# A change to a kernel

A Trainium2 kernel in Tile. Each change is traced through the code before it is run; then its result is given, and at the end why.

## The inputs

From the reference program:

~~~python
kernel_name = 'mk_conv_attn_hybrid_d4_conv_nchw128_0f295e'
~~~

The reference program's inputs, by name, type and shape:

~~~text
x: float32 [16, 128, 28, 28]
L0_conv_W: float32 [128, 128, 3, 3]
L1_conv_w1: float32 [128, 128, 3, 3]
L1_conv_w2: float32 [128, 128, 3, 3]
L1_conv_gamma1: float32 [128]
L1_conv_beta1: float32 [128]
L1_conv_mean1: float32 [128]
L1_conv_var1: float32 [128]
L1_conv_gamma2: float32 [128]
L1_conv_beta2: float32 [128]
L1_conv_mean2: float32 [128]
L1_conv_var2: float32 [128]
L2_attn_W: float32 [128, 128]
L2_attn_v: float32 [128]
L2_ffn_router_w: float32 [128, 8]
L2_ffn_router_b: float32 [8]
L2_ffn_expert_w: float32 [8, 128, 128]
L2_ffn_expert_b: float32 [8, 128]
L3_attn_W: float32 [384, 128]
L3_attn_b: float32 [384]
L3_ffn_sigma: float32 [16]
L3_ffn_phi: float32 [4096, 16]
L3_ffn_M_u: float32 [4, 3, 128, 128]
L3_ffn_M_phi_plus: float32 [4, 16, 128, 128]
L3_ffn_M_phi_minus: float32 [4, 16, 128, 128]
L3_ffn_log_weights: float32 [4]
L3_ffn_gumbel: float32 [4]
~~~

## The kernel

This version passes the check below. Parts that the changes do not touch are left out, as marked.

~~~python
from contextlib import ExitStack
import concourse.bass as bass
import concourse.tile as tile
from concourse import bass_isa, mybir
from concourse._compat import with_exitstack
from concourse.masks import make_identity
F32 = mybir.dt.float32
U8 = mybir.dt.uint8
AF = mybir.ActivationFunctionType
ALU = mybir.AluOpType
AX = mybir.AxisListType
PSUM = bass.MemoryType.PSUM
B, C, HW = 16, 128, 28
T = HW * HW
P = 128
PR, PC = 2 * HW + 4, HW + 2
OR = 2 * HW + 2
ROWS = [0, 14, 29, 43]
NCK = 14 * HW
TAPS = [(dy, dx) for dy in range(3) for dx in range(3)]
ACT_TAPS = [0, 2, 6, 8]
MAX_TAPS = [(1,), (3, 4), (5, 7)]
KINDS = [("a", 0), ("m", (1,)), ("a", 2), ("m", (3, 4)), ("a", 6), ("m", (5, 7)), ("a", 8)]
# ... lines 24 to 31 stand in the diff
NS = 4
NAR = 3
class Steps:
    def __init__(self, *gens):
        self.gens = [g for g in gens if g is not None]
    def step(self, n=1):
        while n and self.gens:
            try:
                next(self.gens[0])
                n -= 1
            except StopIteration:
                self.gens.pop(0)
    def drain(self):
        while self.gens:
            self.step()
def bc(ap, axis, n):
    ap = ap.unsqueeze(axis)
    return ap.to_broadcast([n if i == axis else s for i, s in enumerate(ap.shape)])
def rows_of(ap, n):
    return ap.unsqueeze(0).to_broadcast([n, ap.shape[0]])
@with_exitstack
def kernel_body(ctx: ExitStack, tc: tile.TileContext, a: dict, out: bass.AP):
    nc = tc.nc
    keep = ctx.enter_context(tc.tile_pool(name="keep", bufs=1))
    ident = keep.tile([P, P], F32, name="ident")
    make_identity(nc, ident)
    ones = keep.tile([P, P], F32, name="ones")
    nc.vector.memset(ones, 1.0)
    mhalf = keep.tile([P, NK], F32, name="mhalf")
    nc.vector.memset(mhalf, -0.5)
    levels = keep.tile([P, B, T], U8, name="levels")
    conv_layers(tc, a, levels, ident, ones, mhalf)
    token_layers(tc, a, out, levels, ident, ones, mhalf)
def rsqrt(nc, out, x, eps, mhalf):
    nc.vector.tensor_scalar(out, x, eps, None, ALU.add)
    nc.gpsimd.tensor_tensor(out, out, mhalf, ALU.pow)
@with_exitstack
def conv_layers(ctx, tc, a, levels, ident, ones, mhalf):
    nc = tc.nc
    const = ctx.enter_context(tc.tile_pool(name="a_const", bufs=1))
    xpool = ctx.enter_context(tc.tile_pool(name="a_x", bufs=2))
    small = ctx.enter_context(tc.tile_pool(name="a_small", bufs=2))
    abspool = ctx.enter_context(tc.tile_pool(name="a_abs", bufs=8))
    maxpool = ctx.enter_context(tc.tile_pool(name="a_max", bufs=8))
    ypool = ctx.enter_context(tc.tile_pool(name="a_y", bufs=3))
    psacc = ctx.enter_context(tc.tile_pool(name="a_acc", bufs=1, space=PSUM))
    psm = ctx.enter_context(tc.tile_pool(name="a_psm", bufs=4, space=PSUM))
    NP = B // 2
    def load_x(p):
        x = xpool.tile([P, 2, T], F32, tag="x", name=f"x{p}")
# ... lines 82 to 84 left out
    w0 = const.tile([P, 9, P], F32, name="w0")
    nc.scalar.dma_start(w0, a["L0_conv_W"])
    wq = {}
    for name in ("L1_conv_w1", "L1_conv_w2"):
        wq[name] = const.tile([P, 9, P], F32, name=name)
        nc.scalar.dma_start(wq[name], a[name])
    bnp = const.tile([P, 8], F32, name="bnp")
    for i, name in enumerate(("gamma1", "beta1", "mean1", "var1", "gamma2", "beta2", "mean2", "var2")):
        nc.sync.dma_start(bnp[:, i : i + 1], a["L1_conv_" + name].unsqueeze(1))
    sel = {}
    for name, factor in (("a", -1.0), ("m", -2.0)):
        sel[name] = const.tile([P, 63], F32, name="sel_" + name)
        nc.vector.memset(sel[name], 0.0)
        nc.vector.memset(sel[name][:, 31:32], factor)
    grp = const.tile([P, P], F32, name="grp")
    nc.gpsimd.memset(grp, 0.25)
    g3 = grp.rearrange("p (g c) -> p g c", c=4)
    nc.gpsimd.affine_select(out=g3, in_=g3, pattern=[[-4, 32], [0, 4]], base=0, channel_multiplier=1,
                            compare_op=ALU.is_ge, fill=0.0)
    nc.gpsimd.affine_select(out=g3, in_=g3, pattern=[[4, 32], [0, 4]], base=3, channel_multiplier=-1,
                            compare_op=ALU.is_ge, fill=0.0)
    pads = [const.tile([P, PR, PC], F32, name=f"pad{i}") for i in range(2)]
    x1p = const.tile([P, PR, PC], F32, name="x1p")
    q1p = const.tile([P, PR, PC], F32, name="q1p")
    for t in (*pads, x1p, q1p):
        nc.vector.memset(t, 0.0)
    nw0 = const.tile([P, 9, P], F32, name="nw0")
    nc.scalar.mul(nw0, w0, -1.0)
    wsum = const.tile([P, P], F32, name="wsum")
    flat = [k for ks in MAX_TAPS for k in ks]
    nc.vector.tensor_tensor(wsum, w0[:, flat[0], :], w0[:, flat[1], :], ALU.add)
    for k in flat[2:]:
        nc.vector.tensor_tensor(wsum, wsum, w0[:, k, :], ALU.add)
    sw_ps = psm.tile([P, 512], F32, tag="psm", name="sw_ps")
    nc.tensor.matmul(sw_ps[:, :1], wsum, ones[:, :1], start=True, stop=True)
    sw = const.tile([P, 1], F32, name="sw")
    nc.vector.tensor_copy(sw, sw_ps[:, :1])
    def quantized_weights():
        for name, w in wq.items():
            nc.scalar.activation(w, w, AF.Tanh)
            mx = small.tile([P, 1], F32, tag="mx", name="mx_" + name)
            nc.vector.tensor_reduce(mx, w.rearrange("p k f -> p (k f)"), AX.X, ALU.max, apply_absolute_value=True)
# ... lines 127 to 137 left out
    def norms():
        for i, unit in ((0, NLEV), (1, NLEV * NLEV)):
# ... lines 140 to 143 left out
            bias = const.tile([P, 1], F32, name=f"bias{i}")
# ... lines 145 to 151 left out
    def group_norm(p):
        x, pad = xs[p], pads[p % 2]
        stats = small.tile([P, 2, 2, 6], F32, tag="stats", name=f"stats{p}")
        mv = small.tile([P, 2, 2], F32, tag="mv", name=f"mv{p}")
        for im in range(2):
            for h in range(2):
                nc.vector.bn_stats(stats[:, im, h, :], x[:, im, h * NCK : (h + 1) * NCK])
            nc.vector.bn_aggr(mv[:, im, :], stats[:, im])
        yield
        ps = psm.tile([P, 512], F32, tag="psm", name=f"gm_ps{p}")
        nc.tensor.matmul(ps[:, :2], grp, mv[:, :, 0], start=True, stop=True)
        gm = small.tile([P, 2], F32, tag="gm", name=f"gm{p}")
        nc.vector.tensor_copy(gm, ps[:, :2])
        dev = small.tile([P, 2], F32, tag="dev", name=f"dev{p}")
        nc.vector.tensor_tensor(dev, mv[:, :, 0], gm, ALU.subtract)
        nc.vector.tensor_tensor(dev, dev, dev, ALU.mult)
        nc.vector.tensor_tensor(dev, dev, mv[:, :, 1], ALU.add)
        yield
        ps = psm.tile([P, 512], F32, tag="psm", name=f"gv_ps{p}")
        nc.tensor.matmul(ps[:, :2], grp, dev, start=True, stop=True)
        rstd = small.tile([P, 2], F32, tag="rstd", name=f"rstd{p}")
        rsqrt(nc, rstd, ps[:, :2], 1e-5, mhalf[:, :2])
        yield
        for im in range(2):
            nc.vector.tensor_scalar(
                inner(pad, im), x[:, im, :].rearrange("p (h w) -> p h w", w=HW),
                gm[:, im : im + 1], rstd[:, im : im + 1], ALU.subtract, ALU.mult,
            )
            yield
    def window(t, tap, row, n):
        dy, dx = TAPS[tap]
        return t[:, row + dy : row + dy + n, dx : dx + HW]
    def l1_distances(p, background):
        pad = pads[p % 2]
        accs = [psacc.tile([P, 512], F32, tag=f"acc{c}", name=f"acc{p}_{c}") for c in range(4)]
        for i, k in enumerate(flat):
            for c in range(4):
                nc.tensor.matmul(accs[c][:, :NCK], ones, window(pad, k, ROWS[c], 14), start=i == 0, stop=False)
        for m in range(32):
            for kind, taps in KINDS:
                made = []
                for j in range(4):
                    f = 32 * j + m
                    if kind == "a":
                        d = abspool.tile([P, OR, HW], F32, tag="abs", name=f"abs{p}_{f}_{taps}")
                        nc.scalar.activation(d, window(pad, taps, 0, OR), AF.Abs, bias=nw0[:, taps, f : f + 1])
                    else:
                        d = maxpool.tile([P, OR, HW], F32, tag="max", name=f"max{p}_{f}_{taps[0]}")
                        nc.vector.tensor_scalar(d, window(pad, taps[0], 0, OR), w0[:, taps[0], f : f + 1], None, ALU.max)
                        for k in taps[1:]:
                            nc.vector.scalar_tensor_tensor(
                                d, window(pad, k, 0, OR), w0[:, k, f : f + 1], d, ALU.max, ALU.add)
                    made.append(d)
# ... lines 205 to 213 left out
                background.step()
        background.drain()
        for c in range(4):
            im, r = divmod(ROWS[c], 29)
            nc.vector.scalar_tensor_tensor(
                inner(x1p, im)[:, r : r + 14, :], accs[c][:, :NCK].rearrange("p (h w) -> p h w", w=HW), sw,
                xs[p][:, im, r * HW : r * HW + NCK].rearrange("p (h w) -> p h w", w=HW), ALU.add, ALU.add,
            )
    def conv(src, w, c):
        ps = psm.tile([P, 512], F32, tag="psm", name="conv_ps")
        for i, k in enumerate(CONV_TAPS):
            nc.tensor.matmul(ps[:, :NCK], w[:, k, :], window(src, k, ROWS[c], 14),
                             start=i == 0, stop=i == len(CONV_TAPS) - 1)
        return ps
    def quantized_convs(p):
        for c in range(4):
            im, r = divmod(ROWS[c], 29)
            ps = conv(x1p, wq["L1_conv_w1"], c)
            y = ypool.tile([P, 14, HW], F32, tag="y", name=f"y1_{p}_{c}")
            yf = y.rearrange("p h w -> p (h w)")
            nc.scalar.activation(yf, ps[:, :NCK], AF.Relu, bias=bn[0][1], scale=bn[0][0])
            nc.vector.tensor_scalar(yf, yf, 1.0, NLEV, ALU.min, ALU.mult)
            nc.vector.tensor_scalar(inner(q1p, im)[:, r : r + 14, :], y, MAGIC, MAGIC, ALU.add, ALU.subtract)
            yield
        for c in range(4):
            im, r = divmod(ROWS[c], 29)
            ps = conv(q1p, wq["L1_conv_w2"], c)
            y = ypool.tile([P, 14, HW], F32, tag="y", name=f"y2_{p}_{c}")
            yf = y.rearrange("p h w -> p (h w)")
            nc.scalar.activation(yf, ps[:, :NCK], AF.Identity, bias=bn[1][1], scale=bn[1][0])
            nc.vector.tensor_tensor(y, y, inner(x1p, im)[:, r : r + 14, :], ALU.add)
            nc.vector.tensor_scalar(yf, yf, 0.0, 1.0, ALU.max, ALU.min)
            nc.vector.tensor_scalar(yf, yf, NLEV, MAGIC, ALU.mult, ALU.add)
            nc.vector.tensor_scalar(levels[:, 2 * p + im, r * HW : r * HW + NCK], yf, MAGIC, None, ALU.subtract)
            yield
    Steps(group_norm(0)).drain()
    for p in range(NP):
        if p + 1 < NP:
            xs[p + 1] = load_x(p + 1)
        l1_distances(p, Steps(
            *((quantized_weights(), norms()) if p == 0 else (quantized_convs(p - 1),)),
# ... lines 255 to 260 stand in the diff
    const = ctx.enter_context(tc.tile_pool(name="b_const", bufs=1))
# ... lines 262 to 268 stand in the diff
        return psm.tile([P, 512], F32, tag="psm", name=name)
    def load(name, shape, src, eng=None):
        t = const.tile(shape, F32, name=name)
        (eng or nc.sync).dma_start(t, src)
        return t
    wa = load("wa", [P, P], a["L2_attn_W"])
    vz = const.tile([P, 63], F32, name="vz")
# ... lines 276 to 282 stand in the diff
    for i in range(NT):
        nc.sync.dma_start(eb[NE * i : NE * i + NE, i, :], a["L2_ffn_expert_b"])
    wqkv = load("wqkv", [P, 3 * P], a["L3_attn_W"])
    bqk = const.tile([P, 2], F32, name="bqk")
    for i in range(2):
# ... lines 288 to 316 stand in the diff
    m_ar = const.tile([P, NAR, P], F32, name="m_ar")
    mask = const.tile([P, TH], F32, name="mask")
    def spectral_weights():
        lw = two.tile([P, NS], F32, tag="lw", name="lw")
        nc.sync.dma_start(lw, rows_of(a["L3_ffn_log_weights"], P))
        gu = two.tile([P, NS], F32, tag="gu", name="gu")
        nc.sync.dma_start(gu, rows_of(a["L3_ffn_gumbel"], P))
        sg = const.tile([P, NK], F32, name="sg")
        nc.sync.dma_start(sg, rows_of(a["L3_ffn_sigma"], P))
        quarter = const.tile([P, NK], F32, name="quarter")
        nc.vector.memset(quarter, 0.25)
        nc.gpsimd.tensor_tensor(sg, sg, quarter, ALU.pow)
        nc.vector.tensor_tensor(lw, lw, gu, ALU.add)
        s1 = two.tile([P, 1], F32, tag="s1", name="s1")
        nc.vector.tensor_reduce(s1, lw, AX.X, ALU.max)
        nc.vector.tensor_scalar(lw, lw, s1, None, ALU.subtract)
        nc.scalar.activation(lw, lw, AF.Exp)
        nc.vector.tensor_reduce(s1, lw, AX.X, ALU.add)
        nc.vector.reciprocal(s1, s1)
        soft = const.tile([P, NS], F32, name="soft")
        nc.vector.tensor_scalar(soft, lw, s1, None, ALU.mult)
        yield
        hard = const.tile([P, NS], F32, name="hard")
        nc.vector.tensor_reduce(s1, soft, AX.X, ALU.max)
        nc.vector.tensor_scalar(hard, soft, s1, None, ALU.is_equal)
        nc.vector.tensor_tensor(hard, hard, falling[:, :NS], ALU.mult)
        nc.vector.tensor_reduce(s1, hard, AX.X, ALU.max)
        nc.vector.tensor_scalar(hard, hard, s1, None, ALU.is_equal)
        w = const.tile([P, NS], F32, name="mix")
        nc.vector.tensor_tensor(w, hard, soft, ALU.subtract)
        nc.vector.tensor_tensor(w, w, soft, ALU.add)
        nc.vector.tensor_scalar(mask, ones[:, :1].to_broadcast([P, TH]), hard[:, 0:1], None, ALU.mult)
        for i in range(1, NS):
            nc.vector.tensor_scalar(mask[:, : TH >> i], mask[:, : TH >> i], hard[:, i : i + 1], None, ALU.add)
        yield
        def mixed(dst, src):
            nc.vector.tensor_scalar(dst, src[:, 0], w[:, 0:1], None, ALU.mult)
# ... lines 354 to 367 stand in the diff
                got.append(t)
            me, mo = m_even[:, k : k + 2, :], m_odd[:, k : k + 2, :]
            mixed(me, got[0])
            mixed(mo, got[1])
            yield
            s = bc(sg[:, k : k + 2], 2, P)
            dif = got[0][:, 0]
            nc.vector.tensor_tensor(dif, me, mo, ALU.subtract)
            nc.vector.tensor_tensor(me, me, mo, ALU.add)
# ... lines 377 to 492 stand in the diff
            n = min(3, NT - i0)
# ... lines 494 to 505 stand in the diff
                                               ALU.mult, ALU.add)
# ... lines 507 to 542 stand in the diff
                nc.vector.scalar_tensor_tensor(cur, pick, -2.0, cur, ALU.mult, ALU.add)
            picks.append(pick)
            yield
        nc.vector.tensor_tensor(den, den, r1, ALU.add)
# ... lines 547 to 656 stand in the diff
                s = 2 + par - j
                nc.tensor.matmul(acc[par][:, :TH], m_ar[:, j, :], ut[:, s : s + 2 * TH - 1 : 2],
                                 start=j == 0, stop=False)
            yield
        jobs = [(k, odd, par) for k in range(NK) for odd in range(2) for par in range(2)]
        def mix(job, u):
            k, odd, par = job
            to = par ^ odd
# ... lines 665 to 688 stand in the diff
            nc.vector.tensor_tensor(s, s, tt[:, par : par + 2 * TH - 1 : 2], ALU.add)
        nc.sync.dma_start(out[b], y)
        yield
    Steps(head(0)).drain()
    for b in range(B):
        prev = b - 1
        scores(
            b,
            Steps(attend(prev) if b else None),
            Steps(
                *((experts(prev), linear_attention(prev), spectral(prev)) if b else (spectral_weights(), bands())),
                head(b + 1) if b + 1 < B else None,
# ... lines 701 to 703 left out
def _laid_out(inputs):
    import numpy as np
    got = {k: np.asarray(v) for k, v in inputs.items()}
    got["x"] = got["x"].reshape(B, C, T)
    for name in ("L0_conv_W", "L1_conv_w1", "L1_conv_w2"):
        got[name] = got[name].transpose(1, 2, 3, 0).reshape(P, 9, P)
    got["L2_attn_W"] = got["L2_attn_W"].T
    got["L3_attn_W"] = got["L3_attn_W"].T
    phi = got["L3_ffn_phi"][:T].reshape(TH, 2, NK).transpose(1, 2, 0).reshape(2 * NK, TH)
    got["L3_ffn_phi"] = np.concatenate([np.zeros((2 * NK, HB - 1), phi.dtype), phi], axis=1)
    return {k: np.ascontiguousarray(v) for k, v in got.items()}
def kernel(**inputs):
    import concourse.bacc as _bacc
    from concourse.bass_utils import run_bass_kernel_spmd as _run
# ... lines 718 to 724 left out
    out = nc.dram_tensor("out_0_dram", (B, C, T), F32, kind="ExternalOutput").ap()
# ... lines 726 to 729 left out
~~~

## The check

Each version is built for the chip and then run in the instruction-level simulator with its race detector on. The run must end, and the outputs must be finite and agree with the reference within bounds. A version can fail by a data race, a semaphore race, a deadlock, NaN or inf, wrong values, a read of memory that it has not written, or a refusal by the build. The simulator fills memory that was never written with NaN and refuses most reads of bytes that still belong to an earlier tile. Tile gives a tile its slot at its first write; tiles of one tag take their slots in the order in which the code first writes them, while other ready work may be reordered; a deadlock over slots is found when the kernel is built.

## Change 1, to the kernel above

~~~diff
--- before.py
+++ after.py
@@ -24,8 +24,11 @@
 CONV_TAPS = [1, 2, 3, 4, 5, 6, 7]
 MAGIC = 12582912.0
 NLEV = 15.0
-TB, NT = 112, 7
-HB, NH = 98, 4
+TB, NT, Q = 112, 7, 28
+TW = NT * P
+HB = 98
+WIN = T // 2 + 2
+SPAN = T // 2 + TB
 TH = T // 2
 NE = 8
 NK = 16
@@ -255,6 +258,12 @@
             group_norm(p + 1) if p + 1 < NP else None,
         ))
     Steps(quantized_convs(NP - 1)).drain()
+def blk(ap, i):
+    return ap[:, i * P : (i + 1) * P]
+def cols(ap, lo, n):
+    return ap[:, lo // Q * 32 : (lo + n) // Q * 32].rearrange("p (n c) -> p n c", c=32)[:, :, :Q]
+def in_rows(ap):
+    return ap.rearrange("p (n c) -> p n c", c=Q)
 @with_exitstack
 def token_layers(ctx, tc, a, out, levels, ident, ones, mhalf):
     nc = tc.nc
@@ -262,7 +271,8 @@
     one = ctx.enter_context(tc.tile_pool(name="b_one", bufs=1))
     two = ctx.enter_context(tc.tile_pool(name="b_two", bufs=2))
     three = ctx.enter_context(tc.tile_pool(name="b_three", bufs=3))
-    pss = ctx.enter_context(tc.tile_pool(name="b_pss", bufs=1, space=PSUM))
+    ring = ctx.enter_context(tc.tile_pool(name="b_ring", bufs=4))
+    pss = ctx.enter_context(tc.tile_pool(name="b_pss", bufs=2, space=PSUM))
     psacc = ctx.enter_context(tc.tile_pool(name="b_psacc", bufs=2, space=PSUM))
     psm = ctx.enter_context(tc.tile_pool(name="b_psm", bufs=4, space=PSUM))
     def ps(name):
@@ -276,7 +286,7 @@
     nc.vector.memset(vz, 0.0)
     nc.sync.dma_start(vz[:, 31:32], a["L2_attn_v"].unsqueeze(1))
     rw = load("rw", [P, NE], a["L2_ffn_router_w"])
-    rb = load("rb", [TB, NE], rows_of(a["L2_ffn_router_b"], TB))
+    rb = load("rb", [P, NE], rows_of(a["L2_ffn_router_b"], P))
     ew = load("ew", [P, NE, P], a["L2_ffn_expert_w"].rearrange("e d c -> d e c"))
     eb = const.tile([P, NT, P], F32, name="eb")
     nc.vector.memset(eb, 0.0)
@@ -288,29 +298,54 @@
         nc.sync.dma_start(bqk[:, i : i + 1], a["L3_attn_b"][i * P : (i + 1) * P].unsqueeze(1))
     bqk1 = const.tile([P, 2], F32, name="bqk1")
     nc.vector.tensor_scalar(bqk1, bqk, 1.0, None, ALU.add)
-    bv = load("bv", [TB, P], rows_of(a["L3_attn_b"][2 * P : 3 * P], TB))
-    causal = const.tile([TB, TB], F32, name="causal")
+    bv = load("bv", [P, P], rows_of(a["L3_attn_b"][2 * P : 3 * P], P))
+    causal = const.tile([P, P], F32, name="causal")
     nc.gpsimd.memset(causal, 1.0)
-    nc.gpsimd.affine_select(out=causal, in_=causal, pattern=[[1, TB]], base=0, channel_multiplier=-1,
+    nc.gpsimd.affine_select(out=causal, in_=causal, pattern=[[1, P]], base=0, channel_multiplier=-1,
                             compare_op=ALU.is_ge, fill=0.0)
     falling = const.tile([P, NE], F32, name="falling")
     for e in range(NE):
         nc.vector.memset(falling[:, e : e + 1], float(NE - e))
-    band = const.tile([HB, 2 * NK, TH], F32, name="band")
-    flip = const.tile([HB, HB], F32, name="flip")
+    picks_tokens = const.tile([P, TB], F32, name="picks_tokens")
+    nc.vector.tensor_copy(picks_tokens.rearrange("p (q c) -> p q c", c=Q),
+                          ident.rearrange("p (q c) -> p q c", c=32)[:, :, :Q])
+    held = const.tile([P, 1], F32, name="held")
+    nc.vector.tensor_reduce(held, picks_tokens, AX.X, ALU.add)
+    nowhere = const.tile([P, 1], F32, name="nowhere")
+    nc.vector.tensor_scalar(nowhere, held, 1.0, 1e30, ALU.subtract, ALU.mult)
+    nc.vector.tensor_scalar(bv, bv, held, None, ALU.mult)
+    near = const.tile([P, SPAN], F32, name="near")
+    far = ring.tile([P, SPAN], F32, tag="th", name="far")
+    nc.gpsimd.memset(near, 0.0)
+    nc.gpsimd.memset(far, 0.0)
+    for q in range(4):
+        rows = slice(32 * q, 32 * q + 32)
+        for t, sign, base, op, fill in (
+            (near, 1, 0, ALU.not_equal, 0.5), (near, -1, 1, ALU.is_gt, 1.0),
+            (far, 1, -T // 2, ALU.not_equal, 0.5), (far, 1, -T // 2, ALU.is_ge, 1.0),
+        ):
+            nc.gpsimd.affine_select(out=t[rows], in_=t[rows], pattern=[[sign, SPAN]], base=base - sign * Q * q,
+                                    channel_multiplier=-sign, compare_op=op, fill=fill)
+    nc.vector.tensor_tensor(near, near, far, ALU.mult)
+    nc.vector.tensor_scalar(near, near, held, None, ALU.mult)
+    band = const.tile([P, 2 * NK, TH], F32, name="band")
+    flip = const.tile([P, P], F32, name="flip")
     nc.gpsimd.memset(flip, 0.0)
-    nc.gpsimd.affine_select(out=flip, in_=flip, pattern=[[1, HB]], base=1 - HB, channel_multiplier=1,
+    nc.gpsimd.affine_select(out=flip, in_=flip, pattern=[[1, P]], base=1 - P, channel_multiplier=1,
                             compare_op=ALU.not_equal, fill=1.0)
     def bands():
         phi = a["L3_ffn_phi"]
         row = phi.shape[1]
+        low = P - HB
         for r in range(0, 2 * NK, 2):
-            t = two.tile([HB, 2, TH], F32, tag="mload", name=f"band_in{r}")
-            nc.sync.dma_start(t, bass.AP(phi.tensor, r * row, [[1, HB], [row, 2], [1, TH]]))
+            t = ring.tile([P, 2, TH], F32, tag="th", name=f"band_in{r}")
+            nc.gpsimd.memset(t[:low, :, :low], 0.0)
+            nc.sync.dma_start(t[:low, :, low:], bass.AP(phi.tensor, r * row, [[1, low], [row, 2], [1, TH - low]]))
+            nc.sync.dma_start(t[low:], bass.AP(phi.tensor, r * row, [[1, HB], [row, 2], [1, TH]]))
             for k in range(2):
                 q = ps(f"band{r}")
-                nc.tensor.matmul(q[:HB, :TH], flip, t[:, k, :], start=True, stop=True)
-                nc.scalar.copy(band[:, r + k, :], q[:HB, :TH])
+                nc.tensor.matmul(q[:, :TH], flip, t[:, k, :], start=True, stop=True)
+                nc.scalar.copy(band[:, r + k, :], q[:, :TH])
             yield
     m_even = const.tile([P, NK, P], F32, name="m_even")
     m_odd = const.tile([P, NK, P], F32, name="m_odd")
@@ -354,14 +389,14 @@
             for i in range(1, NS):
                 nc.vector.scalar_tensor_tensor(dst, src[:, i], w[:, i : i + 1], dst, ALU.mult, ALU.add)
         for j in range(NAR):
-            t = two.tile([P, NS, 2, P], F32, tag="mload", name=f"m_ar{j}")
+            t = ring.tile([P, NS, 2, P], F32, tag="th", name=f"m_ar{j}")
             nc.sync.dma_start(t[:, :, 0, :], a["L3_ffn_M_u"][:, j].rearrange("s d e -> d s e"))
             mixed(m_ar[:, j, :], t[:, :, 0, :])
         yield
         for k in range(0, NK, 2):
             got = []
             for name in ("plus", "minus"):
-                t = two.tile([P, NS, 2, P], F32, tag="mload", name=f"m_{name}{k}")
+                t = ring.tile([P, NS, 2, P], F32, tag="th", name=f"m_{name}{k}")
                 for i in range(NS):
                     nc.sync.dma_start(
                         t[:, i], a["L3_ffn_M_phi_" + name][i, k : k + 2].rearrange("k d e -> d k e"))
@@ -377,116 +412,146 @@
             nc.vector.tensor_tensor(me, me, s, ALU.mult)
             nc.vector.tensor_tensor(mo, dif, s, ALU.mult)
             yield
+    n1s = [const.tile([P, NT, P + 1], F32, name=f"n1_{i}") for i in range(2)]
+    for t in n1s:
+        nc.vector.memset(t[:, :, P : P + 1], 1.0)
+    vx = const.tile([P, NT, P + 1], F32, name="vx")
+    nc.vector.tensor_copy(vx[:, :, P : P + 1], bc(held, 1, NT))
+    ut = const.tile([P, 2 + 8 * P], F32, name="ut")
+    nc.gpsimd.memset(ut, 0.0)
+    sc = const.tile([P, NT, TW], F32, name="sc")
+    nc.gpsimd.memset(sc, 1.0)
+    xt, qt, kt = (const.tile([P, TW], F32, name=name) for name in ("xt", "qt", "kt"))
+    for t in (xt, qt, kt):
+        nc.gpsimd.memset(t, 0.0)
     def layer_norm(dst, t, eps, name):
-        stats = two.tile([TB, NT, 6], F32, tag="ln_stats", name="st_" + name)
-        mv = two.tile([TB, NT, 2], F32, tag="ln_mv", name="mv_" + name)
+        stats = two.tile([P, NT, 6], F32, tag="ln_stats", name="st_" + name)
+        mv = two.tile([P, NT, 2], F32, tag="ln_mv", name="mv_" + name)
         for i in range(NT):
             nc.vector.bn_stats(stats[:, i, :], t[:, i, :])
             nc.vector.bn_aggr(mv[:, i, :], stats[:, i, :])
-        yield
-        rstd = two.tile([TB, NT], F32, tag="ln_rstd", name="rs_" + name)
-        rsqrt(nc, rstd, mv[:, :, 1], eps, mhalf[:TB, :NT])
+        rstd = two.tile([P, NT], F32, tag="ln_rstd", name="rs_" + name)
+        rsqrt(nc, rstd, mv[:, :, 1], eps, mhalf[:, :NT])
+        yield
         yield
         for i in range(NT):
             nc.vector.tensor_scalar(dst[:, i, :], t[:, i, :], mv[:, i, 0:1], rstd[:, i : i + 1],
                                     ALU.subtract, ALU.mult)
         yield
+    def later(jobs, lag):
+        for s in range(len(jobs) + lag):
+            if s < len(jobs):
+                jobs[s][0]()
+            if s >= lag:
+                jobs[s - lag][1]()
+            yield
     def to_channels(dst, t, name):
+        jobs = []
         for i0 in range(0, NT, 4):
             n = min(4, NT - i0)
-            q = ps("tc_" + name)
-            for i in range(n):
-                nc.tensor.transpose(q[:, i * TB : (i + 1) * TB], t[:, i0 + i, :P], ident[:TB, :TB])
-            nc.scalar.copy(dst[:, i0 * TB : (i0 + n) * TB], q[:, : n * TB])
-            yield
+            def first(i0=i0, n=n, got={}):
+                q = got[i0] = ps("tc_" + name)
+                for i in range(n):
+                    nc.tensor.transpose(blk(q, i), t[:, i0 + i, :P], ident)
+            def second(i0=i0, n=n, got=first.__defaults__[2]):
+                nc.scalar.copy(dst(i0 * TB, n * TB), cols(got[i0], 0, n * TB))
+            jobs.append((first, second))
+        yield from later(jobs, 2)
     def to_tokens(dst, t, name):
+        jobs = []
         for i0 in range(0, NT, 4):
             n = min(4, NT - i0)
-            q = ps("tt_" + name)
-            for i in range(n):
-                nc.tensor.transpose(q[:TB, i * P : (i + 1) * P], t[:, (i0 + i) * TB : (i0 + i + 1) * TB], ident)
-            nc.scalar.copy(dst[:, i0 : i0 + n, :P], q[:TB, : n * P].rearrange("p (n c) -> p n c", c=P))
-            yield
+            def first(i0=i0, n=n, got={}):
+                q = got[i0] = ps("tt_" + name)
+                for i in range(n):
+                    nc.tensor.transpose(q[:, i * P : (i + 1) * P], blk(t, i0 + i), ident)
+            def second(i0=i0, n=n, got=first.__defaults__[2]):
+                nc.scalar.copy(dst[:, i0 : i0 + n, :P], got[i0][:, : n * P].rearrange("p (n c) -> p n c", c=P))
+            jobs.append((first, second))
+        yield from later(jobs, 2)
     state = {}
     def head(b):
-        xc = one.tile([P, T], F32, tag="xc", name=f"xc{b}")
-        nc.vector.tensor_scalar(xc, levels[:, b, :], 1.0 / NLEV, None, ALU.mult)
-        t = two.tile([TB, NT, P], F32, tag="t", name=f"t{b}")
-        yield from to_tokens(t, xc, f"x{b}")
-        n1 = two.tile([TB, NT, P + 1], F32, tag="n1", name=f"n1_{b}")
-        nc.vector.memset(n1[:, :, P : P + 1], 1.0)
+        nc.vector.tensor_scalar(cols(xt, 0, T), in_rows(levels[:, b, :]), 1.0 / NLEV, None, ALU.mult)
+        t = two.tile([P, NT, P], F32, tag="t", name=f"t{b}")
+        yield from to_tokens(t, xt, f"x{b}")
+        n1 = n1s[b % 2]
         yield from layer_norm(n1[:, :, :P], t, 1e-5, f"a{b}")
-        n1t = one.tile([P, T], F32, tag="xc", name=f"n1t{b}")
-        yield from to_channels(n1t, n1, f"n1{b}")
-        wi = two.tile([P, T], F32, tag="wi", name=f"wi{b}")
+        n1t = one.tile([P, T], F32, tag="tt", name=f"n1t{b}")
+        yield from to_channels(lambda lo, n: in_rows(n1t[:, lo : lo + n]), n1, f"n1{b}")
+        wi = two.tile([P, T + SPAN], F32, tag="wi", name=f"wi{b}")
         for h in range(2):
             q = ps(f"wi{b}")
             nc.tensor.matmul(q[:, :TH], wa, n1t[:, h * TH : (h + 1) * TH], start=True, stop=True)
+            yield
+            yield
             nc.scalar.copy(wi[:, h * TH : (h + 1) * TH], q[:, :TH])
-            yield
+        nc.vector.tensor_copy(wi[:, T:], wi[:, :SPAN])
         state[b] = t, n1, wi
     def scores(b, first, rest):
         wi = state[b][2]
-        units = sum(28 * (2 if NT - ib > 4 else 1) for ib in range(NT))
-        done = 0
-        sc = None
         for ib in range(NT):
-            n = (NT - ib) * TB
-            nch = 2 if n > 512 else 1
-            w = n // nch
-            sp = pss.tile([P, 2, 512], F32, tag="sp", name=f"sp{b}_{ib}")
-            for m in range(32):
-                js = [j for j in range(4) if 32 * j + m < TB]
-                for c in range(nch):
-                    lo = ib * TB + c * w
-                    th = three.tile([P, 4, 448], F32, tag="th", name=f"th{b}_{ib}_{m}_{c}", bufs=4)
-                    for k, j in enumerate(js):
-                        i = ib * TB + 32 * j + m
-                        nc.vector.tensor_scalar(th[:, k, :w], wi[:, lo : lo + w], wi[:, i : i + 1], None, ALU.add)
-                    nc.scalar.activation(th[:, : len(js), :w], th[:, : len(js), :w], AF.Tanh)
-                    for k, j in enumerate(js):
-                        nc.tensor.matmul(
-                            sp[32 * j : 32 * j + 32, c, :w], vz[:, 31 - m : 63 - m], th[:, k, :w],
-                            start=m == 0, stop=m == (15 if j == 3 else 31),
-                        )
-                    done += 1
-                    if first.gens:
-                        first.step()
-                    elif done % 2:
-                        rest.step()
+            sp = pss.tile([P, 512], F32, tag="sp", name=f"sp{b}_{ib}")
+            units = [(0, (0, 1), SPAN + 2), (0, (2, 3), SPAN + 2)] + [(m, (0, 1, 2, 3), WIN) for m in range(1, Q)]
+            for n, (m, js, w) in enumerate(units):
+                th = ring.tile([P, 4, WIN], F32, tag="th", name=f"th{b}_{ib}_{n}")
+                if m == 0:
+                    th = th.rearrange("p a b -> p (a b)")[:, : 2 * w].rearrange("p (a b) -> p a b", b=w)
+                for k, j in enumerate(js):
+                    i = ib * TB + Q * j + m
+                    lo = i if m else ib * TB
+                    nc.vector.tensor_scalar(th[:, k, :], wi[:, lo : lo + w], wi[:, i : i + 1], None, ALU.add)
+                nc.scalar.activation(th, th, AF.Tanh)
+                for k, j in enumerate(js):
+                    lo = Q * j + m if m else 0
+                    nc.tensor.matmul(
+                        sp[32 * j : 32 * j + 32, lo : lo + w], vz[:, 31 - m : 63 - m], th[:, k, :],
+                        start=m == 0, stop=m == Q - 1, skip_group_check=True,
+                    )
+                if first.gens:
+                    first.step(2)
+                else:
+                    rest.step()
             first.drain()
-            if sc is None:
-                sc = one.tile([TB, NT, T], F32, tag="sc", name=f"sc{b}")
-            for c in range(nch):
-                lo = ib * TB + c * w
-                nc.vector.tensor_copy(sc[:, ib, lo : lo + w], sp[:TB, c, :w])
-            for j0 in range(ib + 1, NT, 4):
-                nb = min(4, NT - j0)
-                q = ps(f"mir{b}")
-                for k in range(nb):
-                    nc.tensor.transpose(q[:TB, k * TB : (k + 1) * TB],
-                                        sc[:, ib, (j0 + k) * TB : (j0 + k + 1) * TB], ident[:TB, :TB])
-                nc.vector.tensor_copy(sc[:, j0 : j0 + nb, ib * TB : (ib + 1) * TB],
-                                      q[:TB, : nb * TB].rearrange("p (n c) -> p n c", c=TB))
+            lo = ib * TB
+            n = min(SPAN, T - lo)
+            row = sc[:, ib, :]
+            nc.vector.tensor_tensor(cols(row, lo, n), in_rows(sp[:, :n]), in_rows(near[:, :n]), ALU.mult)
+            if n < SPAN:
+                nc.vector.tensor_tensor(cols(row, 0, SPAN - n), in_rows(sp[:, n:SPAN]), in_rows(near[:, n:]), ALU.mult)
         rest.drain()
-        state[b] = *state[b][:2], sc
+    def mirrored(jobs, name):
+        def first(n0, got={}):
+            q = got[n0] = ps(f"mir_{name}")
+            for k, (r, c, _) in enumerate(jobs[n0 : n0 + 4]):
+                nc.tensor.transpose(blk(q, k), blk(sc[:, r, :], c), ident)
+        def second(n0, got=first.__defaults__[0]):
+            for k, (r, c, adds) in enumerate(jobs[n0 : n0 + 4]):
+                d, s = cols(sc[:, c, :], r * TB, TB), cols(got[n0], k * TB, TB)
+                if adds:
+                    nc.vector.tensor_tensor(d[:adds], d[:adds], s[:adds], ALU.add)
+                else:
+                    nc.vector.tensor_copy(d, s)
+        yield from later([(lambda n0=n0: first(n0), lambda n0=n0: second(n0)) for n0 in range(0, len(jobs), 4)], 2)
     def attend(b):
-        t, n1, sc = state[b]
-        mx = two.tile([TB, NT], F32, tag="mx", name=f"mx{b}")
+        t, n1 = state[b][:2]
+        yield from mirrored([(r, r, P) for r in range(NT)] + [(r, (r + 4) % NT, P // 2) for r in range(NT)], f"a{b}")
+        yield from mirrored([(r, (r + d) % NT, 0) for d in (1, 2, 3) for r in range(NT)], f"b{b}")
+        mx = two.tile([P, NT], F32, tag="mx", name=f"mx{b}")
         for i in range(NT):
-            nc.vector.tensor_reduce(mx[:, i : i + 1], sc[:, i, :], AX.X, ALU.max)
-            yield
-        dg = one.tile([TB, NT, TB], F32, tag="dg", name=f"dg{b}")
-        nc.vector.tensor_tensor(dg, bc(ident[:TB, :TB], 1, NT), bc(mx, 2, TB), ALU.mult)
+            nc.vector.tensor_reduce(mx[:, i : i + 1], cols(sc[:, i, :], 0, T), AX.XY, ALU.max)
+            yield
+        dg = one.tile([P, NT, P], F32, tag="up", name=f"dg{b}")
+        nc.vector.tensor_tensor(dg[:, :, :TB], bc(picks_tokens, 1, NT), bc(mx, 2, TB), ALU.mult)
         yield
         for i0 in range(0, NT, 4):
             n = min(4, NT - i0)
             q = ps(f"mb{b}")
-            nc.tensor.matmul(q[:TB, : n * TB], ones[:TB, :TB], dg[:, i0 : i0 + n, :], start=True, stop=True)
+            nc.tensor.matmul(q[:, : n * TB], ones, dg[:, i0 : i0 + n, :TB], start=True, stop=True)
+            yield
             for k in range(NT):
-                s = sc[:, k, i0 * TB : (i0 + n) * TB]
-                nc.vector.tensor_tensor(s, s, q[:TB, : n * TB], ALU.subtract)
-                nc.scalar.activation(s, s, AF.Exp)
+                s = cols(sc[:, k, :], i0 * TB, n * TB)
+                nc.vector.tensor_tensor(s, s, in_rows(q[:, : n * TB]), ALU.subtract)
+                nc.scalar.activation(s, s, AF.Exp, bias=nowhere)
                 if k % 2:
                     yield
         for i0 in range(0, NT, 3):
@@ -494,12 +559,11 @@
             q = ps(f"av{b}")
             for i in range(n):
                 for k in range(NT):
-                    nc.tensor.matmul(q[:TB, i * (P + 1) : (i + 1) * (P + 1)],
-                                     sc[:, k, (i0 + i) * TB : (i0 + i + 1) * TB], n1[:, k, :],
+                    nc.tensor.matmul(q[:, i * (P + 1) : (i + 1) * (P + 1)], blk(sc[:, k, :], i0 + i), n1[:, k, :],
                                      start=k == 0, stop=k == NT - 1)
                 yield
-            qv = q[:TB, : n * (P + 1)].rearrange("p (n c) -> p n c", c=P + 1)
-            rd = two.tile([TB, 3], F32, tag="rd", name=f"rd{b}_{i0}")
+            qv = q[:, : n * (P + 1)].rearrange("p (n c) -> p n c", c=P + 1)
+            rd = two.tile([P, 3], F32, tag="rd", name=f"rd{b}_{i0}")
             nc.vector.reciprocal(rd[:, :n], qv[:, :, P])
             for i in range(n):
                 nc.vector.scalar_tensor_tensor(t[:, i0 + i, :], qv[:, i, :P], rd[:, i : i + 1], t[:, i0 + i, :],
@@ -507,36 +571,36 @@
             yield
     def experts(b):
         t = state[b][0]
-        n2 = one.tile([TB, NT, P], F32, tag="ln", name=f"n2_{b}")
+        n2 = one.tile([P, NT, P], F32, tag="ln", name=f"n2_{b}")
         yield from layer_norm(n2, t, 1e-5, f"f{b}")
-        n2t = one.tile([P, T], F32, tag="lnt", name=f"n2t{b}")
-        yield from to_channels(n2t, n2, f"n2{b}")
+        yield from to_channels(lambda lo, n: cols(xt, lo, n), n2, f"n2{b}")
         q = ps(f"lg{b}")
         for i in range(NT):
-            nc.tensor.matmul(q[:TB, i * NE : (i + 1) * NE], n2t[:, i * TB : (i + 1) * TB], rw, start=True, stop=True)
-        pr = one.tile([TB, NT, NE], F32, tag="pr", name=f"pr{b}")
-        nc.vector.tensor_tensor(pr, q[:TB, : NT * NE].rearrange("p (n e) -> p n e", e=NE), bc(rb, 1, NT), ALU.add)
-        yield
-        r1 = one.tile([TB, NT], F32, tag="r1", name=f"r1_{b}")
+            nc.tensor.matmul(q[:, i * NE : (i + 1) * NE], blk(xt, i), rw, start=True, stop=True)
+        yield
+        pr = one.tile([P, NT, NE], F32, tag="pr", name=f"pr{b}")
+        nc.vector.tensor_tensor(pr, q[:, : NT * NE].rearrange("p (n e) -> p n e", e=NE), bc(rb, 1, NT), ALU.add)
+        r1 = one.tile([P, NT], F32, tag="r1", name=f"r1_{b}")
         nc.vector.tensor_reduce(r1, pr, AX.X, ALU.max)
         nc.vector.tensor_tensor(pr, pr, bc(r1, 2, NE), ALU.subtract)
         nc.scalar.activation(pr, pr, AF.Exp)
+        yield
         nc.vector.tensor_reduce(r1, pr, AX.X, ALU.add)
         nc.vector.reciprocal(r1, r1)
         nc.vector.tensor_tensor(pr, pr, bc(r1, 2, NE), ALU.mult)
         yield
-        fall = bc(falling[:TB, :], 1, NT)
-        cur = one.tile([TB, NT, NE], F32, tag="cur", name=f"cur{b}")
+        fall = bc(falling, 1, NT)
+        cur = one.tile([P, NT, NE], F32, tag="cur", name=f"cur{b}")
         nc.vector.tensor_copy(cur, pr)
         picks = []
-        den = one.tile([TB, NT], F32, tag="den", name=f"den{b}")
+        den = one.tile([P, NT], F32, tag="den", name=f"den{b}")
         for k in range(2):
-            pick = one.tile([TB, NT, NE], F32, tag=f"pick{k}", name=f"pick{k}_{b}")
+            pick = one.tile([P, NT, NE], F32, tag=f"pick{k}", name=f"pick{k}_{b}")
             top = den if k == 0 else r1
             nc.vector.tensor_reduce(top, cur, AX.X, ALU.max)
             nc.vector.tensor_tensor(pick, cur, bc(top, 2, NE), ALU.is_equal)
             nc.vector.tensor_tensor(pick, pick, fall, ALU.mult)
-            r2 = one.tile([TB, NT], F32, tag="r2", name=f"r2_{b}_{k}")
+            r2 = one.tile([P, NT], F32, tag="r2", name=f"r2_{b}_{k}")
             nc.vector.tensor_reduce(r2, pick, AX.X, ALU.max)
             nc.vector.tensor_tensor(pick, pick, bc(r2, 2, NE), ALU.is_equal)
             if k == 0:
@@ -547,110 +611,107 @@
         nc.vector.reciprocal(den, den)
         nc.vector.tensor_tensor(picks[0], picks[0], picks[1], ALU.add)
         nc.vector.tensor_tensor(pr, pr, bc(den, 2, NE), ALU.mult)
-        gate = one.tile([TB, P], F32, tag="gate", name=f"gate{b}")
+        gate = one.tile([P, P], F32, tag="gate", name=f"gate{b}")
         nc.vector.memset(gate, 0.0)
         g3 = gate[:, : NT * NE].rearrange("p (n e) -> p n e", e=NE)
         nc.vector.tensor_tensor(g3, pr, picks[0], ALU.mult)
         yield
         q = ps(f"gt{b}")
-        nc.tensor.transpose(q[:, :TB], gate, ident[:TB, :TB])
-        gt = one.tile([P, TB], F32, tag="gt", name=f"gt{b}")
-        nc.scalar.copy(gt, q[:, :TB])
+        nc.tensor.transpose(q[:, :P], gate, ident)
+        yield
+        gt = one.tile([P, P], F32, tag="gt", name=f"gt{b}")
+        nc.scalar.copy(gt, q[:, :P])
         yield
         for i in range(NT):
             q = ps(f"eb{b}")
-            nc.tensor.matmul(q[:TB, :P], gt, eb[:, i, :], start=True, stop=True)
-            nc.vector.tensor_tensor(t[:, i, :], t[:, i, :], q[:TB, :P], ALU.add)
-            yield
+            nc.tensor.matmul(q[:, :P], gt, eb[:, i, :], start=True, stop=True)
+            qs = []
             for h in range(2):
-                q = ps(f"ex{b}")
-                nc.tensor.matmul(q[:TB, :], n2t[:, i * TB : (i + 1) * TB], ew[:, 4 * h : 4 * h + 4, :],
-                                 start=True, stop=True)
+                qs.append(ps(f"ex{b}"))
+                nc.tensor.matmul(qs[h], blk(xt, i), ew[:, 4 * h : 4 * h + 4, :], start=True, stop=True)
+            yield
+            nc.vector.tensor_tensor(t[:, i, :], t[:, i, :], q[:, :P], ALU.add)
+            for h in range(2):
                 for e in range(4):
                     g = i * NE + 4 * h + e
-                    nc.vector.scalar_tensor_tensor(t[:, i, :], q[:TB, e * P : (e + 1) * P], gate[:, g : g + 1],
+                    nc.vector.scalar_tensor_tensor(t[:, i, :], qs[h][:, e * P : (e + 1) * P], gate[:, g : g + 1],
                                                    t[:, i, :], ALU.mult, ALU.add)
                 yield
     def linear_attention(b):
         t = state[b][0]
-        n3 = one.tile([TB, NT, P], F32, tag="ln", name=f"n3_{b}")
+        n3 = one.tile([P, NT, P], F32, tag="ln", name=f"n3_{b}")
         yield from layer_norm(n3, t, 1e-5, f"l{b}")
-        n3t = one.tile([P, T], F32, tag="lnt", name=f"n3t{b}")
-        yield from to_channels(n3t, n3, f"n3{b}")
-        qk = []
-        for i in range(2):
-            d = one.tile([P, T], F32, tag=f"qk{i}", name=f"qk{i}_{b}")
+        yield from to_channels(lambda lo, n: cols(xt, lo, n), n3, f"n3{b}")
+        for i, d in ((0, qt), (1, kt)):
             for h in range(2):
                 q = ps(f"qk{b}")
-                nc.tensor.matmul(q[:, :TH], wqkv[:, i * P : (i + 1) * P], n3t[:, h * TH : (h + 1) * TH],
+                nc.tensor.matmul(q[:, :TH], wqkv[:, i * P : (i + 1) * P], cols(xt, h * TH, TH),
                                  start=True, stop=True)
-                s = d[:, h * TH : (h + 1) * TH]
-                nc.vector.tensor_scalar(s, q[:, :TH], bqk[:, i : i + 1], 0.0, ALU.add, ALU.min)
+                yield
+                s, z = cols(d, h * TH, TH), in_rows(q[:, :TH])
+                nc.vector.tensor_scalar(s, z, bqk[:, i : i + 1], 0.0, ALU.add, ALU.min)
                 nc.scalar.activation(s, s, AF.Exp)
-                nc.vector.scalar_tensor_tensor(s, q[:, :TH], bqk1[:, i : i + 1], s, ALU.add, ALU.max)
                 yield
-            qk.append(d)
-        qt, kt = qk
-        vx = one.tile([TB, NT, P + 1], F32, tag="vx", name=f"vx{b}")
-        nc.vector.memset(vx[:, :, P : P + 1], 1.0)
+                nc.vector.scalar_tensor_tensor(s, z, bqk1[:, i : i + 1], s, ALU.add, ALU.max)
         for i0 in range(0, NT, 4):
             n = min(4, NT - i0)
             q = ps(f"v{b}")
             for i in range(n):
-                nc.tensor.matmul(q[:TB, i * P : (i + 1) * P], n3t[:, (i0 + i) * TB : (i0 + i + 1) * TB],
-                                 wqkv[:, 2 * P :], start=True, stop=True)
-            nc.vector.tensor_tensor(vx[:, i0 : i0 + n, :P], q[:TB, : n * P].rearrange("p (n c) -> p n c", c=P),
-                                    bc(bv, 1, n), ALU.add)
-            yield
-        kk = one.tile([TB, NT, P], F32, tag="ln", name=f"kk{b}")
+                nc.tensor.matmul(q[:, i * P : (i + 1) * P], blk(xt, i0 + i), wqkv[:, 2 * P :],
+                                 start=True, stop=True)
+            yield
+            nc.vector.scalar_tensor_tensor(vx[:, i0 : i0 + n, :P], q[:, : n * P].rearrange("p (n c) -> p n c", c=P),
+                                           held, bc(bv, 1, n), ALU.mult, ALU.add)
+            yield
+        kk = one.tile([P, NT, P], F32, tag="ln", name=f"kk{b}")
         yield from to_tokens(kk, kt, f"k{b}")
-        at = one.tile([TB, NT, TB], F32, tag="dg", name=f"at{b}")
+        at = one.tile([P, NT, P], F32, tag="up", name=f"at{b}")
         for i0 in range(0, NT, 4):
             n = min(4, NT - i0)
             q = ps(f"at{b}")
             for i in range(n):
-                cols = slice((i0 + i) * TB, (i0 + i + 1) * TB)
-                nc.tensor.matmul(q[:TB, i * TB : (i + 1) * TB], kt[:, cols], qt[:, cols], start=True, stop=True)
-            nc.vector.tensor_tensor(at[:, i0 : i0 + n, :], q[:TB, : n * TB].rearrange("p (n c) -> p n c", c=TB),
+                nc.tensor.matmul(q[:, i * P : (i + 1) * P], blk(kt, i0 + i), blk(qt, i0 + i),
+                                 start=True, stop=True)
+            yield
+            nc.vector.tensor_tensor(at[:, i0 : i0 + n, :], q[:, : n * P].rearrange("p (n c) -> p n c", c=P),
                                     bc(causal, 1, n), ALU.mult)
             yield
         kv = None
         for i in range(NT):
             q = ps(f"nu{b}")
-            nc.tensor.matmul(q[:TB, : P + 1], at[:, i, :], vx[:, i, :], start=True, stop=kv is None)
+            nc.tensor.matmul(q[:, : P + 1], at[:, i, :], vx[:, i, :], start=True, stop=kv is None)
             if kv is not None:
-                nc.tensor.matmul(q[:TB, : P + 1], qt[:, i * TB : (i + 1) * TB], kv, start=False, stop=True)
-            rd = two.tile([TB, 1], F32, tag="rd1", name=f"rd1_{b}_{i}")
-            nc.vector.tensor_scalar(rd, q[:TB, P : P + 1], 1e-6, None, ALU.add)
-            nc.vector.reciprocal(rd, rd)
-            nc.vector.scalar_tensor_tensor(t[:, i, :], q[:TB, :P], rd, t[:, i, :], ALU.mult, ALU.add)
+                nc.tensor.matmul(q[:, : P + 1], blk(qt, i), kv, start=False, stop=True)
             if i + 1 < NT:
-                q = ps(f"kv{b}")
-                nc.tensor.matmul(q[:, : P + 1], kk[:, i, :], vx[:, i, :], start=True, stop=True)
+                q2 = ps(f"kv{b}")
+                nc.tensor.matmul(q2[:, : P + 1], kk[:, i, :], vx[:, i, :], start=True, stop=True)
+            yield
+            if i + 1 < NT:
                 new = two.tile([P, P + 1], F32, tag="kv", name=f"kv{b}_{i}")
                 if kv is None:
-                    nc.vector.tensor_copy(new, q[:, : P + 1])
+                    nc.vector.tensor_copy(new, q2[:, : P + 1])
                 else:
-                    nc.vector.tensor_tensor(new, q[:, : P + 1], kv, ALU.add)
+                    nc.vector.tensor_tensor(new, q2[:, : P + 1], kv, ALU.add)
                 kv = new
-            yield
+            rd = two.tile([P, 1], F32, tag="rd1", name=f"rd1_{b}_{i}")
+            nc.vector.tensor_scalar(rd, q[:, P : P + 1], 1e-6, None, ALU.add)
+            nc.vector.reciprocal(rd, rd)
+            nc.vector.scalar_tensor_tensor(t[:, i, :], q[:, :P], rd, t[:, i, :], ALU.mult, ALU.add)
     def spectral(b):
         t = state[b][0]
-        n4 = one.tile([TB, NT, P], F32, tag="ln", name=f"n4_{b}")
+        n4 = one.tile([P, NT, P], F32, tag="ln", name=f"n4_{b}")
         yield from layer_norm(n4, t, 1e-5, f"s{b}")
-        ut = one.tile([P, T + 2], F32, tag="qk1", name=f"ut{b}")
-        nc.vector.memset(ut[:, 0:2], 0.0)
-        yield from to_channels(ut[:, 2:], n4, f"n4{b}")
-        tt = one.tile([P, T], F32, tag="lnt", name=f"tt{b}")
-        yield from to_channels(tt, t, f"t3{b}")
-        up = one.tile([HB, 2, NH, P], F32, tag="up", name=f"up{b}")
+        yield from to_channels(lambda lo, n: in_rows(ut[:, 2 + lo : 2 + lo + n]), n4, f"n4{b}")
+        tt = one.tile([P, T], F32, tag="tt", name=f"tt{b}")
+        yield from to_channels(lambda lo, n: in_rows(tt[:, lo : lo + n]), t, f"t3{b}")
+        up = one.tile([P, 2, 4, P], F32, tag="up", name=f"up{b}")
         for par in range(2):
             q = ps(f"up{b}")
-            for i in range(NH):
-                s = 2 + par + 2 * HB * i
-                nc.tensor.transpose(q[:HB, i * P : (i + 1) * P], ut[:, s : s + 2 * HB - 1 : 2], ident)
-            nc.scalar.copy(up[:, par], q[:HB, :].rearrange("p (n c) -> p n c", c=P))
-            yield
+            for i in range(4):
+                s = 2 + par + 2 * P * i
+                nc.tensor.transpose(q[:, i * P : (i + 1) * P], ut[:, s : s + 2 * P - 1 : 2], ident)
+            yield
+            nc.scalar.copy(up[:, par], q.rearrange("p (n c) -> p n c", c=P))
         acc = [psacc.tile([P, 512], F32, tag="acc", name=f"acc{b}_{par}") for par in range(2)]
         for par in range(2):
             for j in range(NAR):
@@ -665,24 +726,25 @@
             lag = odd and par
             nc.tensor.matmul(acc[to][:, lag:TH], (m_odd if odd else m_even)[:, k, :], u[:, : TH - lag],
                              start=False, stop=k == NK - 1 and odd == 1)
-        held = {}
+        held_ = {}
         for n in range(len(jobs) + 2):
             if n < len(jobs):
                 k, odd, par = jobs[n]
                 q = ps(f"u{b}")
-                for i in range(NH):
-                    nc.tensor.matmul(q[:, HB * i : TH], up[:, par, i, :], band[:, odd * NK + k, : TH - HB * i],
-                                     start=i == 0, stop=i == NH - 1)
+                for i in range(4):
+                    w = TH - P * i
+                    nc.tensor.matmul(q[:, P * i : TH], up[:, par, i, :], band[:, odd * NK + k, :w],
+                                     start=i == 0, stop=i == 3)
             if 2 <= n:
-                mix(jobs[n - 2], held.pop(n - 2)[1])
+                mix(jobs[n - 2], held_.pop(n - 2)[1])
             if 1 <= n <= len(jobs):
                 u = three.tile([P, TH], F32, tag="u", name=f"u{b}_{n - 1}")
-                nc.scalar.copy(u, held[n - 1][0][:, :TH])
-                held[n - 1] = None, u
+                nc.scalar.copy(u, held_[n - 1][0][:, :TH])
+                held_[n - 1] = None, u
             if n < len(jobs):
-                held[n] = q, None
-            yield
-        y = one.tile([P, T], F32, tag="qk0", name=f"y{b}")
+                held_[n] = q, None
+            yield
+        y = one.tile([P, T], F32, tag="up", name=f"y{b}")
         for par in range(2):
             s = y[:, par : par + 2 * TH - 1 : 2]
             nc.vector.tensor_tensor(s, acc[par][:, :TH], mask, ALU.mult)
~~~

### Trace

1. Hunks in order.
 - Constants: Q=28, TW=896, HB=98, WIN=394, SPAN=504; NH is dropped.
 - New module functions `blk`, `cols`, `in_rows`: tokens sit in 32-column groups with 28 used.
 - Pools: `ring` (bufs=4, tag "th"); `pss` goes from 1 to 2 buffers.
 - Constants on 128 partitions: `rb`, `bv`, `causal`, `picks_tokens`, `held`, `nowhere`, `near`, `far`, `band`, `flip`; `bands` loads in two DMAs.
 - `m_ar`, `m_plus`, `m_minus` loads move to tag "th".
 - Fixed buffers `n1s`, `vx`, `ut`, `sc`, `xt`, `qt`, `kt`; `later` delays evacuations; `head` and `scores` are rewritten (half the circle of columns); `mirrored` is new; `attend` changes.
 - `experts`, `linear_attention` and `spectral` move to padded rows; tag "up" is shared by dg, at, up and y.

2. PSUM banks. `sp` is now `[P, 512]`, one bank, times 2; `acc` 2; `psm` 4. That is 8 of 8 banks.

3. SBUF bytes per partition, rounded to 32.
 - keep: 512+512+64+12544 = 13632.
 - const: wa 512, vz 256, rw and rb 64, ew 4096, eb 3584, wqkv 1536, bqk and bqk1 64, bv 512, causal 512, falling 32, picks_tokens 448, held and nowhere 64, near 2016, band 50176, flip 512, m_even and m_odd 16384, m_ar 1536, mask 1568, sg and quarter 128, soft/hard/mix 96, n1s 7232, vx 3616, ut 4128, sc 25088, xt/qt/kt 10752: 134912.
 - one: tt 3136, up 4096, ln 3584, small tiles 992, gate and gt 1024: 12832.
 - two: lw/gu/s1 192, ln_* 576, t 7168, wi 10304, mx/rd/rd1 192, kv 1088: 19520.
 - three: u 4704. ring: 4×6304 = 25216.
 - Sum 210816. The Trainium skill's SBUF page gives about 208 KiB usable, 212992. It fits with about 2,000 bytes to spare. The old version, with sc 21952, th 28672 and mload 8192, stands at a similar total.

4. Score windows. For m≥1, `lo = Q*j + m` reaches 84+27=111, and 111+394=505, inside the bank. For m=0, w=506 from column 0. In `wi` the last read is 672+506=1178 of 1288; `wi[:, T:]` is filled from `wi[:, :SPAN]` after both halves. Does accumulation meet an unset bit? `start=m == 0` writes all 32 rows of each quadrant over columns 0..505, and every later m falls inside that. The PSUM page makes the start clear per bank and quadrant, so quadrants 0,1 and then 2,3 do not disturb each other. The read covers 504 columns, all written.

5. The m=0 view needs 2×506=1012 of 1576 elements. Fine.

6. Mask. `near`, first select: value x−28q−p, fill 0.5 at x=i. Second: 1+i−x>0 is kept, so x>i becomes 1. `far`: 0.5 at x=i+392, 1 below, 0 above. The product is 0.5 at distance 0 and 392, 1 between. The partition number is taken as local to the 32-row slice; the base `- sign*Q*q` agrees with that reading, and the Trainium skill does not say how the select counts channels. `near` times `held` zeroes rows 28..31 of each group.

7. Does `sc` become the whole symmetric matrix? Row block r gets blocks r..r+3 in full and 56 tokens of r+4. For ib=3: n=448, remainder 56, put at column 0. For ib=6: n=112, remainder 392. All are multiples of 28. First `mirrored`: (r,r) adds its transpose, 0.5+0.5 on the diagonal; (r,r+4) transposed is added to block (r+4,r), that is (c,c+3), on 64 padded rows, exactly the 56 tokens. The stale half of (r,r+4) lands in partitions 64..127 and `d[:adds]` drops it. Second `mirrored`: (r,r+1..3) copied to (c,c+6..4), overwriting (r,r+4) whole. The first is exhausted before the second by `yield from`. Reads and writes within each call are disjoint, apart from the diagonal, which is transposed before it is added.

8. Padding values. Gap columns of `sc` stay at 1.0 as no `cols` write touches them; gap rows get finite values, then `bias=nowhere` (−1e30) makes the exponential 0. Gap columns as stationary operand give output rows with a denominator of ones, nonzero. `xt`, `qt`, `kt` gaps remain 0, `vx` gap rows are 0 with `held` in the last column; gap outputs divide 0 by 1e-6. No NaN source appears.

9. Could `xt` or `sc` be overwritten early? `Steps` runs its generators one after another, so experts, linear_attention, spectral and head(b+1) use `xt` in turn. `sc` is written only after `first.drain()`, which ends attend(b−1). `n1s[(b+1) % 2]` is rewritten by head(b+1) after that same drain. Tile orders these accesses.

10. Slots. Tag "th": plus lives across one yield, so one score tile comes between; four slots suffice. psm: `later(…, 2)` holds three of four; experts hold q and two ex, three. Tag "up": dg ends before at, at before up, and y is first written after the last band matmul. Tag "ln": n3 is finished before kk. tt and n1t never overlap.

11. Default dictionaries: `first.__defaults__[2]` is got in (i0, n, got); in `mirrored`, `[0]` is got, as n0 has no default. Right.

12. bands. low=30. Rows 30..127 hold phi[t+p−127]; rows below 30 hold zeros for t<30 and padded index p+t−30 beyond, the same formula. `flip` gives phi[s−r]. The largest index is 97+391=488 in a row of 489. `up` reads `ut` to 771+254=1025 of 1026, zeros past 785. The i=3 matmul has 8 columns and needs only phi[s−r], zero for r>s.

13. Engines. `affine_select` and memset on GpSimd touch SBUF only. The `sp` product has one PSUM input. `held` as scalar is [P,1]. `cols` operands have three dims. `AX.XY` reduces the two free dims of a [P,28,28] view. Matmul moving counts are at most 512. The stop flag at m=27 does not cover every column, but the PSUM page says last_mm has no effect, and `skip_group_check=True` is passed.

14. Weighing. No step ends in a fault. The riskiest access is the half-circle read of `sp`, closed by the m=0 matmuls that write 506 columns for every row. Remaining risk: the 2 KiB of SBUF margin, and the channel count in the sliced select. The forecast is a pass.

Verdict before the run: it passes the check (chance of passing: 80 in 100).

### Result

The version passed the check. It also gave the right result on a Trainium2 chip.

## Why change 1 passed

A near version produced NaN or inf:

~~~text
NonfiniteError: rd0_0_49448 has 16 nonfinite elements, 12.5%
~~~

From that version to this one:

~~~diff
--- before.py
+++ after.py
@@ -421,5 +421,5 @@
     nc.gpsimd.memset(ut, 0.0)
     sc = const.tile([P, NT, TW], F32, name="sc")
-    nc.gpsimd.memset(sc, 0.0)
+    nc.gpsimd.memset(sc, 1.0)
     xt, qt, kt = (const.tile([P, TW], F32, name=name) for name in ("xt", "qt", "kt"))
     for t in (xt, qt, kt):
~~~

The easiest place to break was the stationary operand of the value product in `attend`. `blk(sc[:, k, :], i0 + i)` takes all 128 columns, while every later write to `sc` goes through `cols`, which skips four columns in each group of 32. Those 16 columns per block keep only what `nc.gpsimd.memset(sc, 1.0)` put there.

With 1.0, each of the 16 gap outputs gets a denominator of 7 × 128 = 896, since the last column of `n1` is 1.0. `reciprocal` is then finite.

The near version differs only in that line, `memset(sc, 0.0)`. Its gap denominators sum to exactly 0, and `nc.vector.reciprocal(rd[:, :n], qv[:, :, P])` gives infinity. The message names `rd0_0`, the tile of batch 0, `i0` 0. Its 16 elements at 12.5% make 128 in all: 4 gaps × 4 groups in one column of `rd`, likely met where `rd[:, i : i + 1]` is read, which the message does not say.

The gap rows stay out of the real sums by another line, `bias=nowhere`, which makes their exponentials 0. The rule is arithmetic in the code, with the message. The chip gave the right result for the passing version; the near version's chip behaviour is not run.

The trace in hindsight. Step 8 decided it: "Gap columns of `sc` stay at 1.0 as no `cols` write touches them", so the denominator is nonzero. The near version confirms that exactly. Step 14 nevertheless placed the largest risk at the `sp` read; the run with one changed line shows the fill of `sc` as a real risk that step 8 had already closed.

Step 9 errs in one detail: `spectral` does not use `xt`, as it writes its channels to `ut` and `tt`; its conclusion stands. The byte total of 210816 and a margin of about 2,000 recount, as do 1178 of 1288, 1025 of 1026 and 488 of 489.

Step 6 rested on a reading that "the Trainium skill does not say": channels counted from the start of the 32-row slice. The result settles that doubt, and the one over the SBUF margin.

To carry over. When a layout gains padding lanes and a full-width matmul reads them, follow each padding column to any later division: a zero fill that is harmless in a sum gives a zero denominator, unless something like the 1e-6 is added before the division.
